# A change to a kernel

A Trainium2 kernel in raw Bass. Each change is traced through the code before it is run; then its result is given, and at the end why.

## The inputs

From the reference program:

~~~python
kernel_name = 'mk_decoder_preln_d1_seqx_r8_b2b85b'
~~~

The reference program's inputs, by name, type and shape:

~~~text
x: float32 [32, 56, 256]
ctx_2048: float32 [32, 1500, 256]
mask_BxS2_ik0: int32 [32, 1500]
L0_attn_W_kvd: float32 [256, 64]
L0_attn_b_kvd: float32 [64]
L0_attn_W_ku: float32 [64, 2048]
L0_attn_b_ku: float32 [2048]
L0_attn_W_vu: float32 [64, 2048]
L0_attn_b_vu: float32 [2048]
L0_attn_W_kr: float32 [64, 1024]
L0_attn_b_kr: float32 [1024]
L0_attn_W_qd: float32 [256, 192]
L0_attn_b_qd: float32 [192]
L0_attn_W_qu: float32 [192, 2048]
L0_attn_b_qu: float32 [2048]
L0_attn_W_qr: float32 [192, 1024]
L0_attn_b_qr: float32 [1024]
L0_attn_W_o: float32 [2048, 256]
L0_attn_b_o: float32 [256]
L0_xattn_Wq: float32 [256, 256]
L0_xattn_bq: float32 [256]
L0_xattn_Wk: float32 [256, 256]
L0_xattn_bk: float32 [256]
L0_xattn_Wv: float32 [256, 256]
L0_xattn_bv: float32 [256]
L0_xattn_Wo: float32 [256, 256]
L0_xattn_bo: float32 [256]
L0_xattn_ln_gamma: float32 [256]
L0_xattn_ln_beta: float32 [256]
L0_xattn_residual_scale: float32 []
L0_ffn_w_gating: float32 [2, 256, 1024]
L0_ffn_w_linear: float32 [1024, 256]
~~~

## The kernel

This version passes the check below. Parts that the changes do not touch are left out, as marked.

~~~python
from contextlib import ExitStack
import numpy as np
import concourse.bass as bass
from concourse import mybir
F32 = mybir.dt.float32
F32R = mybir.dt.float32r
BF16 = mybir.dt.bfloat16
FP8 = mybir.dt.float8e4
I32 = mybir.dt.int32
ACT = mybir.ActivationFunctionType
ALU = mybir.AluOpType
AX_X = mybir.AxisListType.X
P = 128
B, S, H = 32, 56, 256
KT = H // P
PAIRS = B // 2
T = 2 * S
SUP = 4
PPS = PAIRS // SUP
N = PPS * T
NH = 16
HD, RD, KVC, QC = 128, 64, 64, 192
HR = RD // 2
A_SCALE = 1.0 / float(np.sqrt(HD + RD))
QUADS = NH // 4
# ... lines 26 to 30 left out
CL = 1500
TK = 125
TILES = CL // TK
CHUNKS = 3
CK = CL // CHUNKS
TPC = CK // TK
XD = H // NH
# ... lines 38 to 43 stand in the diff
F = 1024
# ... lines 45 to 48 left out
WCH = 1024
WSTART = 3
def build(nc, d, out):
    with ExitStack() as ctx:
        banks = ctx.enter_context(nc.psum_tensor("banks", [P, 8, 512], F32))
        bank = [banks[:, i, :] for i in range(8)]
        X = ctx.enter_context(nc.sbuf_tensor("X", [T, PAIRS, H], F32))
        ident = ctx.enter_context(nc.sbuf_tensor("ident", [P, P], F32))
        MV2 = ctx.enter_context(nc.sbuf_tensor("MV2", [T, PAIRS, 2], F32))
        latent_attention(nc, d, (bank, X, (MV2,), ident, banks))
        MV3 = ctx.enter_context(nc.sbuf_tensor("MV3", [T, PAIRS, 2], F32))
        WG8 = ctx.enter_context(nc.sbuf_tensor("WG8", [P, 2 * KT * F], BF16))
        WL8 = ctx.enter_context(nc.sbuf_tensor("WL8", [P, FT * H], BF16))
        mem = (bank, X, (MV2, MV3, WG8, WL8), ident, banks)
# ... lines 63 to 65 left out
    def sb(name, shape, dt=F32):
        return stack.enter_context(nc.sbuf_tensor(f"{tag}_{name}", shape, dt))
    def sem(name):
        return stack.enter_context(nc.semaphore(f"{tag}_{name}"))
# ... lines 70 to 100 left out
        for kt in range(KT):
# ... lines 102 to 110 left out
        s, kt = n // KT, n % KT
# ... lines 112 to 114 left out
    bank, X, ffm, ident, banks = mem
    with ExitStack() as stack:
        sb, sem = tools(nc, stack, "la")
        WD = sb("WD", [P, KT, H])
        bD = sb("bD", [P, 2])
        Aq = [[sb(f"Aq{i}{part}", [P, NH, P], F32R) for i in range(2)] for part in ("high", "low")]
# ... lines 121 to 123 left out
        WKR = [sb(f"WKR{part}", [P, NH * RD], F32R) for part in ("high", "low")]
        AqS = [[sb(f"AqS{i}{part}", [P, NH * RD], F32R) for i in range(2)] for part in ("high", "low")]
        WKS = [sb(f"WKS{part}", [P, NH * RD], F32R) for part in ("high", "low")]
# ... lines 127 to 139 left out
    bank, X, ffm, ident, banks = mem
# ... lines 141 to 143 left out
        sb, sem = tools(nc, stack, "fw")
# ... lines 145 to 148 left out
        WO = sb("WO", [P, NH, H])
        BQU = sb("BQU", [P, NH])
        BVU = sb("BVU", [P, NH])
        BO = sb("BO", [T, H])
        PROD = sb("PROD", [P, NH])
        ONES = sb("ONES", [P, T])
# ... lines 155 to 301 left out
    bank, X, ffm, ident, banks = mem
    XT, WD, bD, Aq, AqS, U, BQ, CC, WKR, WKS, BKR, BQS, BKS, WVO, OB, COS, SIN, MASK = la
    S_BANK, T_BANK, Z_BANK, O_BANK = 4, 5, 6, 7
# ... lines 305 to 313 left out
        sb, sem = tools(nc, stack, "ll")
        C = [sb(f"C{i}", [P, NR]) for i in range(2)]
        CP = [[sb(f"C{i}{part}", [P, NR], F32R) for i in range(2)] for part in ("high", "low")]
# ... lines 317 to 340 left out
        cqs_ready, mc_ready, s_done, s_masked, max_ready, nmax_ready = (sem(s) for s in ("cqs_ready", "mc_ready", "s_done", "s_masked", "max_ready", "nmax_ready"))
        exp_done, rsum_ready, pn_ready, t_done, pt_ready = (sem(s) for s in ("exp_done", "rsum_ready", "pn_ready", "t_done", "pt_ready"))
        z_done, z_ready, o_done, o_read, x_added = (sem(s) for s in ("z_done", "z_ready", "o_done", "o_read", "x_added"))
# ... lines 344 to 363 left out
                def split_products(dst, stationary, moving, tiles):
                    for n, i in enumerate(tiles):
                        for a, c in ((0, 0), (0, 1), (1, 0)):
                            mm = nc.tensor.matmul(dst, stationary(a, i), moving(c, i), start=(n == 0 and a == c),
                                                  stop=(n == len(tiles) - 1 and a == 1))
                    return mm
# ... lines 370 to 412 left out
                def scores(par, u, k):
                    p, j = k // QUADS, k % QUADS
                    for q in range(4):
                        h = 4 * j + q
                        mm = nc.tensor.matmul(bank[S_BANK][0:T, q * T:(q + 1) * T], Q[1 - par][:, h, p * T:(p + 1) * T],
                                              K[1 - par][:, h, p * T:(p + 1) * T], start=True, stop=True)
                    mm.then_inc(s_done, 1)
# ... lines 420 to 424 left out
                def values(par, u, k):
                    pe.wait_ge(pt_ready, u + 1)
                    for half in range(2):
                        mm = nc.tensor.matmul(bank[Z_BANK][half * KVC:(half + 1) * KVC, 0:2 * T],
                                              KV[par][:, k // QUADS, :], PT[k % 2][:, half::2, :], start=True, stop=True)
                    mm.then_inc(z_done, 1)
# ... lines 431 to 670 left out
                def keys(r, par, k):
                    pool.wait_ge(tile_read, r * READS + place(k, 4) - 1)
                    add_sines(K[par], k, KR, r * 2 * NH + 4 * k + 2)
# ... lines 674 to 690 left out
def cross_attention(nc, d, mem):
    bank, X, ffm, ident, banks = mem
    with ExitStack() as stack:
        sb, sem = tools(nc, stack, "xa")
        WO = sb("WO", [P, KT, H])
        WK, WV = ([sb(f"{w}{part}", [P, KT, H], F32R) for part in ("high", "low")] for w in ("WK", "WV"))
        bq, bk, bv = (sb(b, [P, KT]) for b in ("bq", "bk", "bv"))
        BO = sb("BO", [T, H])
        RS = sb("RS", [T, 1])
        GAM, BET = sb("GAM", [T, H]), sb("BET", [T, H])
        QT = [sb(f"QT{part}", [P, KT, B * S], F32R) for part in ("high", "low")]
        D4 = sb("D4", [P, 4])
        D2 = sb("D2", [P, 2])
        SCL = sb("SCL", [TK, B * TILES])
# ... lines 705 to 716 stand in the diff
        sb, sem = tools(nc, stack, "xq")
        XN = sb("XN", [T, PAIRS, H])
        XT = sb("XT", [P, KT, B * S])
        WQ, WK0, WV0 = (sb(w, [P, KT, H]) for w in ("WQ", "WK0", "WV0"))
        MI = sb("MI", [TK, B * TILES], I32)
        MF = sb("MF", [TK, B * TILES])
        AT = sb("AT", [TK, B * TILES])
        RS0 = sb("RS0", [T, 1])
        BO0 = sb("BO0", [T, H])
        MV2, _MV3, WG8, WL8 = ffm
# ... lines 727 to 733 stand in the diff
        xn_ready, turned, bank_read = sem("xn_ready"), sem("turned"), sem("bank_read")
        q_done, q_high, q_read = sem("q_done"), sem("q_high"), sem("q_read")
        mask_step, rs_step, high_ready, low_ready = sem("mask_step"), sem("rs_step"), sem("high_ready"), sem("low_ready")
        with nc.Block() as block:
            @block.sync
            def _(sp):
                for tile, name in ((WQ, "Wq"), (WK0, "Wk"), (WV0, "Wv"), (WO, "Wo")):
                    sp.dma_start(tile[:, :, :], d[name].rearrange("(k p) n -> p k n", p=P)).then_inc(w_in, 16)
                for tile, name in ((bq, "bq"), (bk, "bk"), (bv, "bv"), (BO0, "bo"), (RS0, "rs"), (D4, "diag4"), (D2, "diag2"),
                                   (GAM, "gamma"), (BET, "beta")):
# ... lines 744 to 750 left out
            def _(dve):
                def clamp_chunk(c):
                    src, _dst, at = chunks[c]
                    dve.wait_ge(wg_in if src is WR else wl_in, 16)
                    nc.vector.tensor_scalar(TF[c][:, :], src[:, at], FP8_MAX, -FP8_MAX, ALU.min, ALU.max, saturate=False)
                    dve.wait_ge(wq_half, c + 1)
                    nc.vector.tensor_scalar(CF[c][:, :], HF[c][:, :], FP8_MAX / 2, -FP8_MAX / 2, ALU.min, ALU.max).then_inc(wq_clamped, 1)
# ... lines 758 to 764 stand in the diff
                    normalize(nc, n2, XN[:, g, :], X, g).then_inc(xn_ready, 1)
                dve.wait_ge(w_in, 16 * 13)
                nc.vector.tensor_scalar(RS[:, :], RS0[:, :], 0.0, RS_MAX, ALU.max, ALU.min).then_inc(rs_step, 1)
                dve.wait_ge(rs_step, 1)
                nc.vector.tensor_scalar(BO[:, :], BO0[:, :], RS[:, 0:1], None, ALU.mult).then_inc(rs_step, 1)
                for n in range(SUP * KT):
                    s, m = n // KT, n % KT
                    at = slice(s * N, (s + 1) * N)
# ... lines 773 to 784 left out
            def _(pool):
# ... lines 786 to 790 left out
                nc.gpsimd.tensor_scalar(SCL[:, :], AT[:, :], 1.0 / float(np.sqrt(XD)), None, ALU.mult).then_inc(mask_step, 1)
                nc.gpsimd.tensor_scalar(BIA[:, :], AT[:, :], CLIP, -CLIP, ALU.mult, ALU.add).then_inc(mask_step, 1)
                for i, (parts, whole) in enumerate(((WK, WK0), (WV, WV0))):
                    pool.wait_ge(high_ready, i + 1)
# ... lines 795 to 801 stand in the diff
                    src, _dst, at = chunks[c]
                    act.wait_ge(wg_in if src is WR else wl_in, 16)
                    nc.scalar.activation(HF[c][:, :], src[:, at], ACT.Copy, scale=0.5, saturate=False).then_inc(wq_half, 1)
# ... lines 805 to 807 left out
                for parts, whole in ((WK, WK0), (WV, WV0)):
                    nc.scalar.activation(parts[0][:, :, :], whole[:, :, :], ACT.Copy).then_inc(high_ready, 1)
                for n in range(SUP * KT):
                    s, m = n // KT, n % KT
                    act.wait_ge(q_done, n + 1)
                    nc.scalar.activation(QT[0][:, m, s * N:(s + 1) * N], bank[4 + n % 4][:, 0:N], ACT.Identity,
                                         bias=bq[:, m:m + 1]).then_inc(q_high, 1)
                    if n >= WSTART:
                        half_chunk(n - WSTART)
# ... lines 817 to 824 stand in the diff
                pe.wait_ge(w_in, 16 * 13)
                for n in range(SUP * KT):
# ... lines 827 to 830 left out
                    for kt in range(KT):
# ... lines 832 to 854 stand in the diff
        OM = sb("OM", [P, KT, S])
        DM = sb("DM", [P, KT, S])
        OR = sb("OR", [P, KT, S])
        DR = sb("DR", [P, KT, S])
        DE = sb("DE", [P, KT, S])
        RD_ = sb("RD", [P, KT, S])
        CR = sb("CR", [P, KT, S])
        CN = sb("CN", [P, KT, T])
        _MV2, MV3, _WG8, _WL8 = ffm
        DL = sb("DL", [T, H])
        DS, DMV, DV, DLN, DR_ = (sb(f"dn_{n}", [T, w]) for n, w in (("stats", 6), ("mv", 2), ("var", 1), ("log", 1), ("rstd", 1)))
        NS, NMV = sb("n3_stats", [T, 6]), sb("n3_mv", [T, 2])
# ... lines 867 to 873 stand in the diff
        pv_done, den_done, o_half, o_read, d_half, d_read, post = (
            sem(s) for s in ("pv_done", "den_done", "o_half", "o_read", "d_half", "d_read", "post"))
# ... lines 876 to 882 stand in the diff
        def pairs(eng, body):
            body(0, True, False)
            with eng.Fori(1, PAIRS - 1) as g:
                body(g, False, False)
# ... lines 887 to 905 stand in the diff
                nc.gpsimd.memset(ONES[:, :], 1.0).then_inc(ones_ready, 1)
                pool.wait_ge(ones_ready, 1)
                def add_delta(g):
                    pool.wait_ge(dn_ready, g + 1)
                    nc.gpsimd.tensor_tensor(DL[:, :], DL[:, :], GAM[:, :], ALU.mult).then_inc(affine, 1)
                    pool.wait_ge(affine, g * 2 + 1)
                    nc.gpsimd.tensor_tensor(DL[:, :], DL[:, :], BET[:, :], ALU.add).then_inc(affine, 1)
                    pool.wait_ge(affine, g * 2 + 2)
# ... lines 914 to 1032 stand in the diff
                def delta_rstd(g):
                    act.wait_ge(dn_var, g + 1)
# ... lines 1035 to 1113 stand in the diff
                    else:
                        dve.wait_ge(post, b * POST + 3)
                        nc.vector.tensor_tensor(CN[:, :, j * S:(j + 1) * S], CR[:, :, :], bv[:, :].unsqueeze(2).to_broadcast([P, KT, S]),
# ... lines 1117 to 1123 stand in the diff
                    dve.wait_ge(of, g + 1)
                def delta_step(g, i):
                    if i == 0:
                        nc.vector.bn_stats(DS[:, :], DL[:, :]).then_inc(dn_stats, 1)
                    elif i == 1:
                        nc.vector.bn_aggr(DMV[:, :], DS[:, :]).then_inc(dn_aggregated, 1)
                    elif i == 2:
                        nc.vector.tensor_scalar(DV[:, :], DMV[:, 1:2], EPS, None, ALU.add).then_inc(dn_var, 1)
                    elif i == 3:
                        nc.vector.tensor_scalar(DL[:, :], DL[:, :], DMV[:, 0:1], DR_[:, 0:1], ALU.subtract, ALU.mult).then_inc(dn_ready, 1)
                    elif i == 4:
                        nc.vector.bn_stats(NS[:, :].unsqueeze(1), X[:, bass.ds(g, 1), :]).then_inc(n3_stats, 1)
                    elif i == 5:
                        nc.vector.bn_aggr(NMV[:, :], NS[:, :]).then_inc(n3_aggregated, 1)
# ... lines 1138 to 1181 stand in the diff
                    await_step(PAIRS - 1, step)
                    delta_step(PAIRS - 1, step)
def feed_forward(nc, d, mem, out):
    bank, X, ffm, ident, banks = mem
    with ExitStack() as stack:
        sb, sem = tools(nc, stack, "ff")
# ... lines 1188 to 1195 left out
        with nc.Block() as block:
            @block.scalar
            def _(act):
# ... lines 1199 to 1201 left out
                for n in range(SUP * KT):
                    s, kt = n // KT, n % KT
# ... lines 1204 to 1364 left out
    rows = np.arange(T)
    seen = (rows[:, None] // S == rows[None, :] // S) & (rows[None, :] <= rows[:, None])
    part = np.arange(P)
# ... lines 1368 to 1383 left out
    la, xa, ff = "L0_attn_", "L0_xattn_", "L0_ffn_"
# ... lines 1385 to 1410 left out
~~~

## The check

Each version is built for the chip and then run in the instruction-level simulator with its race detector on. The run must end, and the outputs must be finite and agree with the reference within bounds. A version can fail by a data race, a semaphore race, a deadlock, NaN or inf, wrong values, a read of memory that it has not written, or a refusal by the build. The simulator fills memory that was never written with NaN and refuses most reads of bytes that still belong to an earlier tile. The race detector takes semaphore waits and drains, with what follows from them, as order. Queue order serves between TensorE's matmuls and transposes, except in the row-tile case below; on another engine it does not order a compute instruction's write after an earlier compute instruction's read, whatever the distance. It also counts as data races, when nothing orders them, two engines on one PSUM bank and 32-partition quadrant, reads included; two matmuls from different row tiles of one tiling mode into one bank and quadrant; and two Pool instructions in which different Q7 cores both read or both write the same 16 partitions, the cores being counted from each operand's start partition. A wait on an engine's compute instruction covers its earlier compute instructions. Most reads of SBUF or PSUM bytes last written under another tensor's name are refused, padding included.

## Change 1, to the kernel above

~~~diff
--- before.py
+++ after.py
@@ -38,6 +38,7 @@
 HPT = P // XD
 QW = HPT * S
 PR = 4
+MADE = 5
 CLIP = 50.0
 E_HI, E_LO = float(np.exp(np.float64(CLIP))), float(np.exp(np.float64(-CLIP)))
 RS_MAX = 0.3
@@ -705,12 +706,12 @@
         BIA = sb("BIA", [TK, B * TILES])
         xa = (WK, WV, WO, bk, bv, BO, RS, GAM, BET, QT, D4, D2, SCL, BIA)
         CTX = sb("CTX", [P, KT, CL])
-        CH0 = sb("CH0", [P, KT, CL], F32R)
-        cross_queries(nc, d, mem, xa, bq, CTX, CH0)
-        cross_loop(nc, d, mem, xa, CTX, CH0)
+        CH, CW = (sb(name, [P, KT, CL], F32R) for name in ("CH", "CW"))
+        cross_queries(nc, d, mem, xa, bq, CTX, CH, CW)
+        cross_loop(nc, d, mem, xa, CTX, CH, CW)
 def context_piece(tile, i):
     return tile[:, i % KT, (i // KT) * CK:(i // KT + 1) * CK]
-def cross_queries(nc, d, mem, xa, bq, CTX, CH0):
+def cross_queries(nc, d, mem, xa, bq, CTX, CH, CW):
     bank, X, ffm, ident, banks = mem
     WK, WV, WO, bk, bv, BO, RS, GAM, BET, QT, D4, D2, SCL, BIA = xa
     with ExitStack() as stack:
@@ -727,7 +728,7 @@
         WR, WL = sb("WR", [P, 2 * KT * F]), sb("WL", [P, FT * H])
         chunks = [(src, dst, slice(c * WCH, (c + 1) * WCH)) for src, dst, n in ((WR, WG8, 2 * KT * F), (WL, WL8, FT * H)) for c in range(n // WCH)]
         HF, TF = ([sb(f"{n}{i}", [P, WCH], FP8) for i in range(len(chunks))] for n in ("HF", "TF"))
-        CF, DF = ([sb(f"{n}{i}", [P, WCH], BF16) for i in range(len(chunks))] for n in ("CF", "DF"))
+        CF = [sb(f"CF{i}", [P, WCH], BF16) for i in range(len(chunks))]
         wg_in, wl_in, wq_half, wq_clamped, wq_rest, wq_ready = sem("wg_in"), sem("wl_in"), sem("wq_half"), sem("wq_clamped"), sem("wq_rest"), sem("wq_ready")
         n2 = dict(norm_buffers(sb, sem, "n2"), mv=MV2)
         w_in, mask_in, ctx_in, ctx_high = sem("w_in"), sem("mask_in"), sem("ctx_in"), sem("ctx_high")
@@ -758,7 +759,7 @@
                 def finish_chunk(c):
                     _src, dst, at = chunks[c]
                     dve.wait_ge(wq_rest, c + 1)
-                    nc.vector.scalar_tensor_tensor(out=dst[:, at], in0=DF[c][:, :], scalar=2.0, in1=TF[c][:, :],
+                    nc.vector.scalar_tensor_tensor(out=dst[:, at], in0=CF[c][:, :], scalar=2.0, in1=TF[c][:, :],
                                                    op0=ALU.mult, op1=ALU.add).then_inc(wq_ready, 1)
                 norm_scales(nc, dve, n2)
                 for g in range(PAIRS):
@@ -795,7 +796,10 @@
                     nc.gpsimd.tensor_tensor(parts[1][:, :, :], whole[:, :, :], parts[0][:, :, :], ALU.subtract).then_inc(low_ready, 1)
                 for c in range(len(chunks)):
                     pool.wait_ge(wq_clamped, c + 1)
-                    nc.gpsimd.tensor_tensor(DF[c][:, :], HF[c][:, :], CF[c][:, :], ALU.subtract).then_inc(wq_rest, 1)
+                    nc.gpsimd.tensor_tensor(CF[c][:, :], HF[c][:, :], CF[c][:, :], ALU.subtract).then_inc(wq_rest, 1)
+                for i in range(MADE):
+                    pool.wait_ge(ctx_high, i + 1)
+                    nc.gpsimd.tensor_tensor(context_piece(CW, i), context_piece(CTX, i), context_piece(CH, i), ALU.subtract)
             @block.scalar
             def _(act):
                 def half_chunk(c):
@@ -817,8 +821,8 @@
                 for c in range(SUP * KT - WSTART, len(chunks)):
                     half_chunk(c)
                 act.wait_ge(ctx_in, 16)
-                for i in range(CHUNKS * KT):
-                    nc.scalar.activation(context_piece(CH0, i), context_piece(CTX, i), ACT.Copy).then_inc(ctx_high, 1)
+                for i in range(MADE):
+                    nc.scalar.activation(context_piece(CH, i), context_piece(CTX, i), ACT.Copy).then_inc(ctx_high, 1)
             @block.tensor
             def _(pe):
                 transpose_rows(nc, pe, XN, ident, bank, xn_ready, bank_read, turned)
@@ -832,23 +836,22 @@
                         mm = nc.tensor.matmul(bank[4 + n % 4][:, 0:N], WQ[:, kt, m * P:(m + 1) * P], XT[:, kt, s * N:(s + 1) * N],
                                               start=(kt == 0), stop=(kt == KT - 1))
                     mm.then_inc(q_done, 1)
-def cross_loop(nc, d, mem, xa, CTX, CH0):
+def cross_loop(nc, d, mem, xa, CTX, CH, CW):
     bank, X, ffm, ident, banks = mem
     WK, WV, WO, bk, bv, BO, RS, GAM, BET, QT, D4, D2, SCL, BIA = xa
-    V_BANK, O_BANK, D_BANK = (4, 5), 6, 7
-    KEY_BANK = (4, 5, 0, 1, 2, 3)
-    KS = CHUNKS * KT
+    V_BANK, O_BANK, K_BANK = (4, 5), 6, 7
+    STEPS = CHUNKS * KT
+    ALL = B * STEPS
     AC = TILES - 1
-    LAG = 2
+    K_AHEAD, C_AHEAD = 3, MADE
+    PROJECT, NORM = 3, {4: (0, 1), 5: (2,), 7: (3,), 10: (4, 5), 11: (6,)}
     with ExitStack() as stack:
         sb, sem = tools(nc, stack, "xl")
-        CH = [CH0, sb("CH1", [P, KT, CL], F32R)]
-        CW = [sb(f"CW{i}", [P, KT, CL], F32R) for i in range(2)]
-        KQ = sb("KQ", [P, QUADS, CL], F32R)
+        KX = [sb(f"KX{part}", [P, KT, CL], F32R) for part in ("high", "low")]
         V = [sb(f"V{i}", [TK, H]) for i in range(PR)]
         PB = [sb(f"PB{i}", [TK, KT, QW]) for i in range(PR)]
         ACC = [sb(f"ACC{i}", [TK, KT, QW]) for i in range(2)]
-        QB = [[sb(f"QB{i}{part}", [P, QUADS, 4, S], F32R) for part in ("high", "low")] for i in range(2)]
+        QB = [[sb(f"QB{i}{part}", [P, KT, 4, S], F32R) for part in ("high", "low")] for i in range(2)]
         SCB = [sb(f"SCB{i}", [TK, TILES]) for i in range(2)]
         BIB = [sb(f"BIB{i}", [TK, TILES]) for i in range(2)]
         ONES = sb("ONES", [TK, 32])
@@ -867,7 +870,7 @@
         dn_stats, dn_aggregated, dn_var, dn_log, dn_rstd = (sem(f"dn_{n}") for n in ("stats", "aggregated", "var", "log", "rstd"))
         dn_ready, affine, x_added = sem("dn_ready"), sem("affine"), sem("x_added")
         n3_stats, n3_aggregated, n3_kept = sem("n3_stats"), sem("n3_aggregated"), sem("n3_kept")
-        ctx_in, ctx_high, ctx_low = sem("ctx_in"), sem("ctx_high"), sem("ctx_low")
+        ctx_in, ctx_high, ctx_low = [sem(f"ctx_in{c}") for c in range(CHUNKS)], sem("ctx_high"), sem("ctx_low")
         kh_ready = sem("kh_ready")
         k_done, k_ready, v_done, v_ready = sem("k_done"), sem("k_ready"), sem("v_done"), sem("v_ready")
         s_done, exp_done, clipped, summed = sem("s_done"), sem("exp_done"), sem("clipped"), sem("summed")
@@ -876,7 +879,7 @@
         cn_ready, delta_done, delta_ready = sem("cn_ready"), sem("delta_done"), sem("delta_ready")
         qb_ready, mb_ready, ones_ready = sem("qb_ready"), sem("mb_ready"), sem("ones_ready")
         DELTA_STEPS = 7
-        QB_STEPS = 2 * 2 * 2 * KT
+        QB_STEPS = 2
         POST = 3
         PAIR_COLS = 2 * S
         GROUPS = 4
@@ -887,19 +890,21 @@
             body(PAIRS - 1, False, True)
         def half_rows(half):
             return slice(half * 64, (half + 1) * 64)
-        def piece_at(t):
-            return t - 2 if 2 <= t < 2 + KS else None
+        def more(last, s, ahead):
+            return not last or s + ahead < 2 * STEPS
         with nc.Block() as block:
             @block.sync
             def _(sp):
-                def load(b):
-                    return sp.dma_start(CTX[:, :, :], d["ctxT"][bass.ds(b, 1), :, :].rearrange("b (k p) n -> p (b k) n", p=P))
                 def pair(g, first, last):
-                    for j in range(2):
-                        b = g * 2 + j + 1
-                        if not (last and j == 1):
-                            sp.wait_ge(ctx_low, b * KS)
-                            load(b).then_inc(ctx_in, 16)
+                    for k in range(2 * CHUNKS):
+                        q = CHUNKS + k
+                        c = q % CHUNKS
+                        if last and q >= 2 * CHUNKS:
+                            continue
+                        if not first or KT * (q - CHUNKS + 1) > C_AHEAD:
+                            sp.wait_ge(ctx_low, g * 2 * STEPS + KT * (q - CHUNKS + 1) - C_AHEAD)
+                        src = d["ctxT"][bass.ds(g * 2 + q // CHUNKS, 1), :, c * CK:(c + 1) * CK].rearrange("b (k p) n -> p (b k) n", p=P)
+                        sp.dma_start(CTX[:, :, c * CK:(c + 1) * CK], src).then_inc(ctx_in[c], 16)
                 pairs(sp, pair)
             @block.gpsimd
             def _(pool):
@@ -914,119 +919,144 @@
                     xg = X[:, bass.ds(g, 1), :]
                     nc.gpsimd.tensor_tensor(xg, xg, DL[:, :].unsqueeze(1), ALU.add).then_inc(x_added, 1)
                     pool.wait_ge(x_added, g + 1)
-                def low_pieces(b, j, made=False):
-                    for i in range(KS):
-                        if not made:
-                            pool.wait_ge(ctx_high, (b - 1) * KS + i + 1)
-                        nc.gpsimd.tensor_tensor(context_piece(CW[j], i), context_piece(CTX, i), context_piece(CH[j], i), ALU.subtract).then_inc(ctx_low, 1)
-                    pool.wait_ge(ctx_low, b * KS + KS)
+                def spread_queries(g, j, b):
+                    for part in range(2):
+                        q = QT[part][:, :, bass.ds(g * T + j * S, S)]
+                        nc.gpsimd.tensor_tensor(
+                            QB[j][part][:, :, :, :], q.unsqueeze(2).to_broadcast([P, KT, 4, S]),
+                            D4[:, :].unsqueeze(1).unsqueeze(3).to_broadcast([P, KT, 4, S]), ALU.mult).then_inc(qb_ready, 1)
+                    pool.wait_ge(qb_ready, b * QB_STEPS + QB_STEPS)
+                def mask_columns(g, j, b):
+                    at = bass.ds(g * 2 * TILES + j * TILES, TILES)
+                    nc.gpsimd.tensor_copy(SCB[j][:, :], SCL[:, at])
+                    nc.gpsimd.tensor_copy(BIB[j][:, :], BIA[:, at]).then_inc(mb_ready, 1)
+                    pool.wait_ge(mb_ready, b + 1)
                 def pair(g, first, last):
-                    for j in range(2):
+                    for s in range(2 * STEPS):
+                        j, u = s // STEPS, s % STEPS
                         b = g * 2 + j
-                        if not first:
-                            pool.wait_ge(s_done, g * 2 * TILES - 2 * TILES + (j + 1) * TILES)
-                            pool.wait_ge(exp_done, g * 2 * TILES - 2 * TILES + (j + 1) * TILES)
-                        for half in range(2):
-                            src = half_rows(half)
-                            for part in range(2):
-                                q = QT[part][src, :, bass.ds(g * T + j * S, S)]
-                                for to in range(2):
-                                    for kt in range(KT):
-                                        nc.gpsimd.tensor_tensor(
-                                            QB[j][part][half_rows(to), 2 * kt + half, :, :], q[:, kt, :].unsqueeze(1).to_broadcast([64, 4, S]),
-                                            D4[src, :].unsqueeze(2).to_broadcast([64, 4, S]), ALU.mult).then_inc(qb_ready, 1)
-                        pool.wait_ge(qb_ready, b * QB_STEPS + QB_STEPS)
-                        at = bass.ds(g * 2 * TILES + j * TILES, TILES)
-                        nc.gpsimd.tensor_copy(SCB[j][:, :], SCL[:, at])
-                        nc.gpsimd.tensor_copy(BIB[j][:, :], BIA[:, at]).then_inc(mb_ready, 1)
-                        pool.wait_ge(mb_ready, b + 1)
-                    low_pieces(g * 2 + 1, 1)
-                    if not first:
-                        add_delta(g - 1)
-                    if not last:
-                        low_pieces(g * 2 + 2, 0)
-                low_pieces(0, 0, made=True)
+                        ng, nj = (g, 1) if j == 0 else (g + 1, 0)
+                        if more(last, s, C_AHEAD):
+                            i = (s + C_AHEAD) % STEPS
+                            pool.wait_ge(ctx_high, g * 2 * STEPS + s + 1)
+                            nc.gpsimd.tensor_tensor(context_piece(CW, i), context_piece(CTX, i), context_piece(CH, i), ALU.subtract).then_inc(ctx_low, 1)
+                        if not (last and j == 1):
+                            if u == 1:
+                                if not (first and j == 0):
+                                    pool.wait_ge(s_done, b * TILES)
+                                spread_queries(ng, nj, b + 1)
+                            if u == 2:
+                                if not (first and j == 0):
+                                    pool.wait_ge(exp_done, b * TILES)
+                                mask_columns(ng, nj, b + 1)
+                        if s == 8 and not first:
+                            add_delta(g - 1)
+                spread_queries(0, 0, 0)
+                mask_columns(0, 0, 0)
                 pairs(pool, pair)
                 add_delta(PAIRS - 1)
             @block.tensor
             def _(pe):
-                def values_product(n, t):
-                    pe.wait_ge(clipped, n + 1)
-                    pe.wait_ge(v_ready, n + 1)
+                def split_products(dst, stationary, moving):
                     for kt in range(KT):
-                        for c in range(GROUPS):
-                            mm = nc.tensor.matmul(
-                                bank[O_BANK][c * 32:(c + 1) * 32, kt * PAIR_COLS:(kt + 1) * PAIR_COLS],
-                                V[t % PR][:, kt * P + c * 32:kt * P + (c + 1) * 32],
-                                PB[t % PR][:, kt, c * PAIR_COLS:(c + 1) * PAIR_COLS],
-                                start=(t == 0 and kt == 0), stop=(t == TILES - 1), skip_group_check=True)
+                        for a, c in ((0, 0), (0, 1), (1, 0)):
+                            mm = nc.tensor.matmul(dst, stationary(a, kt), moving(c, kt), start=(kt == 0 and a == c),
+                                                  stop=(kt == KT - 1 and a == 1))
+                    return mm
+                ctx_parts = (CH, CW)
+                def keys(p, i):
+                    c, m = i // KT, i % KT
+                    split_products(bank[K_BANK][:, 0:CK], lambda a, kt: WK[a][:, kt, m * P:(m + 1) * P],
+                                   lambda a, kt: ctx_parts[a][:, kt, c * CK:(c + 1) * CK]).then_inc(k_done, 1)
+                def values(n, u, early=False):
+                    for i in range(2):
+                        t = 2 * u + i
+                        if not early:
+                            pe.wait_ge(v_ready, n * 2 + i - 1)
+                        split_products(bank[V_BANK[i]][0:TK, 0:H], lambda a, kt: ctx_parts[a][:, kt, t * TK:(t + 1) * TK],
+                                       lambda a, kt: WV[a][:, kt, :]).then_inc(v_done, 1)
+                def scores(n, j, u, early):
+                    if u % 2 == 0:
+                        pe.wait_ge(k_ready, n + 2)
+                    for i in range(2):
+                        t = 2 * u + i
+                        if not early:
+                            pe.wait_ge(exp_done, n * 2 + i - 1)
+                        for m in range(KT):
+                            for a, c in ((0, 0), (0, 1), (1, 0)):
+                                for half in range(2):
+                                    rows = half_rows(half)
+                                    mm = nc.tensor.matmul(bank[2 * i + half][0:TK, m * 4 * S:(m + 1) * 4 * S],
+                                                          KX[a][rows, m, t * TK:(t + 1) * TK], QB[j][c][rows, m, :, :],
+                                                          start=(a == c), stop=(a == 1))
+                        mm.then_inc(s_done, 1)
+                def pair_columns(c, kt):
+                    return slice((2 * kt + c % 2) * PAIR_COLS, (2 * kt + c % 2 + 1) * PAIR_COLS)
+                def values_product(n, u):
+                    pe.wait_ge(v_ready, n * 2 + 2)
+                    for i in range(2):
+                        t = 2 * u + i
+                        pe.wait_ge(clipped, n * 2 + i + 1)
+                        for kt in range(KT):
+                            for c in range(GROUPS):
+                                mm = nc.tensor.matmul(
+                                    bank[O_BANK][c * 32:(c + 1) * 32, kt * PAIR_COLS:(kt + 1) * PAIR_COLS],
+                                    V[t % PR][:, kt * P + c * 32:kt * P + (c + 1) * 32],
+                                    PB[t % PR][:, c // 2, pair_columns(c, kt)],
+                                    start=(t == 0 and kt == 0), stop=(t == TILES - 1), skip_group_check=True)
                     mm.then_inc(pv_done, 1)
                 def denominators(b, j):
                     pe.wait_ge(summed, b * AC + AC)
                     for kt in range(KT):
                         for c in range(GROUPS):
                             mm = nc.tensor.matmul(
-                                bank[D_BANK][c * 32:(c + 1) * 32, kt * PAIR_COLS:(kt + 1) * PAIR_COLS], ONES[:, :],
-                                ACC[j][:, kt, c * PAIR_COLS:(c + 1) * PAIR_COLS], start=True, stop=True, skip_group_check=True)
+                                bank[O_BANK][c * 32:(c + 1) * 32, (KT + kt) * PAIR_COLS:(KT + kt + 1) * PAIR_COLS], ONES[:, :],
+                                ACC[j][:, c // 2, pair_columns(c, kt)], start=True, stop=True, skip_group_check=True)
                     mm.then_inc(den_done, 1)
                 def project(g):
                     pe.wait_ge(cn_ready, g * 2 + 2)
                     for kt in range(KT):
-                        mm = nc.tensor.matmul(bank[D_BANK][0:T, 0:H], CN[:, kt, :], WO[:, kt, :], start=(kt == 0), stop=(kt == KT - 1))
+                        mm = nc.tensor.matmul(bank[K_BANK][0:T, 0:H], CN[:, kt, :], WO[:, kt, :], start=(kt == 0), stop=(kt == KT - 1))
                     mm.then_inc(delta_done, 1)
-                def split_products(dst, stationary, moving):
-                    for kt in range(KT):
-                        for a, c in ((0, 0), (0, 1), (1, 0)):
-                            mm = nc.tensor.matmul(dst, stationary(a, kt), moving(c, kt), start=(kt == 0 and a == c),
-                                                  stop=(kt == KT - 1 and a == 1))
-                    return mm
                 def pair(g, first, last):
-                    for j in range(2):
+                    for s in range(2 * STEPS):
+                        j, u = s // STEPS, s % STEPS
+                        n = g * 2 * STEPS + s
                         b = g * 2 + j
-                        n0 = g * 2 * TILES + j * TILES
-                        ctx_parts = (CH[j], CW[j])
-                        before = not (first and j == 0)
-                        for i in range(KS):
-                            c, m = i // KT, i % KT
-                            if before:
-                                pe.wait_ge(v_ready, n0 - 1 + i) if i < 2 else pe.wait_ge(exp_done, n0 - 2 + i // 2)
-                            if m == 0:
-                                pe.wait_ge(ctx_low, b * KS + (c + 1) * KT)
-                            split_products(bank[KEY_BANK[i]][:, 0:CK], lambda a, kt: WK[a][:, kt, m * P:(m + 1) * P],
-                                           lambda a, kt: ctx_parts[a][:, kt, c * CK:(c + 1) * CK]).then_inc(k_done, 1)
-                            if before and i in (1, 3):
-                                t = TILES - LAG + i // 2
-                                values_product(n0 - TILES + t, t)
-                        pe.wait_ge(qb_ready, b * QB_STEPS + QB_STEPS)
-                        for t in range(TILES):
-                            n = n0 + t
-                            vb = bank[V_BANK[t % 2]]
-                            pe.wait_ge(k_ready, b * KS + t + 1) if t < 2 else pe.wait_ge(v_ready, n - 1)
-                            split_products(vb[0:TK, 0:H], lambda a, kt: ctx_parts[a][:, kt, t * TK:(t + 1) * TK],
-                                           lambda a, kt: WV[a][:, kt, :]).then_inc(v_done, 1)
-                            if t >= 2 or before:
-                                pe.wait_ge(exp_done, n - 1)
-                            if t < 2:
-                                pe.wait_ge(k_ready, b * KS + KT * (t + 2))
-                            for quad in range(QUADS):
-                                for part in range(2):
-                                    mm = nc.tensor.matmul(bank[2 * (t % 2) + quad // 2][0:TK, (quad % 2) * 4 * S:(quad % 2 + 1) * 4 * S],
-                                                          KQ[:, quad, t * TK:(t + 1) * TK], QB[j][part][:, quad, :, :],
-                                                          start=(part == 0), stop=(part == 1))
-                            mm.then_inc(s_done, 1)
-                            if t == 2 and before:
+                        if u == 0:
+                            pe.wait_ge(qb_ready, b * QB_STEPS + QB_STEPS)
+                        scores(n, j, u, first and s == 0)
+                        if not (first and s == 0):
+                            pu = (u - 1) % STEPS
+                            if pu == 0 and not (first and j == 0):
+                                pe.wait_ge(d_read, b)
+                            values_product(n - 1, pu)
+                            if pu == STEPS - 1:
                                 denominators(b - 1, 1 - j)
-                            if t >= LAG:
-                                if t == LAG and before:
-                                    pe.wait_ge(o_read, b)
-                                values_product(n - LAG, t - LAG)
-                            if t == 9 and j == 0 and not first:
-                                project(g - 1)
+                        if s == PROJECT and not first:
+                            pe.wait_ge(k_ready, n + K_AHEAD)
+                            project(g - 1)
+                        if more(last, s, 1):
+                            values(n + 1, (u + 1) % STEPS)
+                        if more(last, s, K_AHEAD):
+                            pe.wait_ge(k_ready, n + K_AHEAD)
+                            if s == PROJECT and not first:
+                                pe.wait_ge(delta_ready, g)
+                            i = (s + K_AHEAD) % STEPS
+                            if i % KT == 0:
+                                pe.wait_ge(ctx_low, n + K_AHEAD + KT - C_AHEAD)
+                            keys(n + K_AHEAD, i)
                 pe.wait_ge(ones_ready, 1)
+                for p in range(K_AHEAD):
+                    if p:
+                        pe.wait_ge(k_ready, p)
+                    keys(p, p)
+                    if p == 1:
+                        values(0, 0, early=True)
                 pairs(pe, pair)
-                for t in range(TILES - LAG, TILES):
-                    values_product((B - 1) * TILES + t, t)
+                values_product(ALL - 1, STEPS - 1)
                 denominators(B - 1, 1)
+                pe.wait_ge(k_ready, ALL)
                 project(PAIRS - 1)
             @block.scalar
             def _(act):
@@ -1035,79 +1065,96 @@
                     nc.scalar.activation(DLN[:, :], DV[:, :], ACT.Ln).then_inc(dn_log, 1)
                     act.wait_ge(dn_log, g + 1)
                     nc.scalar.activation(DR_[:, :], DLN[:, :], ACT.Exp, scale=-0.5).then_inc(dn_rstd, 1)
-                def high_piece(b, j, i):
-                    return nc.scalar.activation(context_piece(CH[j], i), context_piece(CTX, i), ACT.Copy).then_inc(ctx_high, 1)
+                def keys_high(p, i):
+                    c, m = i // KT, i % KT
+                    act.wait_ge(k_done, p + 1)
+                    nc.scalar.activation(KX[0][:, m, c * CK:(c + 1) * CK], bank[K_BANK][:, 0:CK], ACT.Identity,
+                                         bias=bk[:, m:m + 1]).then_inc(kh_ready, 1)
+                def values_out(n, u, early=False):
+                    if not early:
+                        act.wait_ge(pv_done, n - 1)
+                    for i in range(2):
+                        act.wait_ge(v_done, n * 2 + i + 1)
+                        nc.scalar.activation(V[(2 * u + i) % PR][:, :], bank[V_BANK[i]][0:TK, 0:H], ACT.Copy).then_inc(v_ready, 1)
                 def pair(g, first, last):
-                    for j in range(2):
+                    for s in range(2 * STEPS):
+                        j, u = s // STEPS, s % STEPS
+                        n = g * 2 * STEPS + s
                         b = g * 2 + j
-                        for i in range(KS):
-                            c, m = i // KT, i % KT
-                            act.wait_ge(k_done, b * KS + i + 1)
-                            for half in range(2):
-                                rows = half_rows(half)
-                                nc.scalar.activation(KQ[rows, 2 * m + half, c * CK:(c + 1) * CK], bank[KEY_BANK[i]][rows, 0:CK], ACT.Identity,
-                                                     bias=bk[rows, m:m + 1]).then_inc(kh_ready, 1)
-                        act.wait_ge(mb_ready, b + 1)
-                        for t in range(TILES):
-                            n = g * 2 * TILES + j * TILES + t
-                            act.wait_ge(v_done, n + 1)
-                            nc.scalar.activation(V[t % PR][:, :], bank[V_BANK[t % 2]][0:TK, 0:H], ACT.Copy).then_inc(v_ready, 1)
-                            act.wait_ge(s_done, n + 1)
-                            if t >= PR:
-                                act.wait_ge(pv_done, n - PR + 1)
-                                act.wait_ge(summed, b * AC + max(1, t - PR))
-                            elif not (first and j == 0):
-                                act.wait_ge(pv_done, n - PR + 1)
-                                act.wait_ge(summed, (b - 1) * AC + TILES - PR + t)
-                            sb0 = 2 * (t % 2)
-                            nc.scalar.activation(PB[t % PR][:, :, :], banks[0:TK, sb0:sb0 + KT, 0:QW], ACT.Exp,
+                        if u == 0:
+                            act.wait_ge(mb_ready, b + 1)
+                        for i in range(2):
+                            t = 2 * u + i
+                            act.wait_ge(s_done, n * 2 + i + 1)
+                            if not (first and s < 2):
+                                act.wait_ge(pv_done, n - 1)
+                                if t >= PR:
+                                    act.wait_ge(summed, b * AC + max(1, t - PR))
+                                else:
+                                    act.wait_ge(summed, (b - 1) * AC + TILES - PR + t)
+                            nc.scalar.activation(PB[t % PR][:, :, :], banks[0:TK, 2 * i:2 * i + KT, 0:QW], ACT.Exp,
                                                  scale=SCB[j][:, t:t + 1], bias=BIB[j][:, t:t + 1]).then_inc(exp_done, 1)
-                            i = piece_at(t)
-                            if i is not None and not (last and j == 1):
-                                if i == 0:
-                                    act.wait_ge(ctx_in, b * 16 + 16)
-                                high_piece(b + 1, 1 - j, i)
-                            if t == 3 and j == 1 and not first:
-                                delta_rstd(g - 1)
+                        if more(last, s, 1):
+                            values_out(n + 1, (u + 1) % STEPS, first and s == 0)
+                        if more(last, s, C_AHEAD):
+                            i = (s + C_AHEAD) % STEPS
+                            if i % KT == 0:
+                                act.wait_ge(ctx_in[i // KT], (g * 2 + (s + C_AHEAD) // STEPS) * 16)
+                            nc.scalar.activation(context_piece(CH, i), context_piece(CTX, i), ACT.Copy).then_inc(ctx_high, 1)
+                        if more(last, s, K_AHEAD):
+                            keys_high(n + K_AHEAD, (s + K_AHEAD) % STEPS)
+                        if s == 6 and not first:
+                            delta_rstd(g - 1)
+                nc.scalar.preload_act_table_set("natural_log_exp_and_others")
+                for p in range(K_AHEAD):
+                    keys_high(p, p)
+                    if p == 1:
+                        values_out(0, 0, early=True)
                 pairs(act, pair)
                 delta_rstd(PAIRS - 1)
             @block.vector
             def _(dve):
-                def clip(n, t):
-                    dve.wait_ge(exp_done, n + 1)
+                def clip(n, i, t):
+                    dve.wait_ge(exp_done, n * 2 + i + 1)
                     pt = PB[t % PR][:, :, :]
                     nc.vector.tensor_scalar(pt, pt, E_HI, E_LO, ALU.min, ALU.max).then_inc(clipped, 1)
-                def add_tile(b, j, n, t):
+                def add_tile(b, j, n, i, t):
                     if t >= 1:
-                        dve.wait_ge(clipped, n + 1)
+                        dve.wait_ge(clipped, n * 2 + i + 1)
                         if t > 1:
                             dve.wait_ge(summed, b * AC + t - 1)
                         prev = PB[0] if t == 1 else ACC[j]
                         nc.vector.tensor_tensor(ACC[j][:, :, :], prev[:, :, :], PB[t % PR][:, :, :], ALU.add).then_inc(summed, 1)
+                def keys_low(p, i):
+                    c, m = i // KT, i % KT
+                    at = slice(c * CK, (c + 1) * CK)
+                    dve.wait_ge(kh_ready, p + 1)
+                    nc.vector.scalar_tensor_tensor(out=KX[1][:, m, at], in0=bank[K_BANK][:, 0:CK], scalar=bk[:, m:m + 1],
+                                                   in1=KX[0][:, m, at], op0=ALU.add, op1=ALU.subtract).then_inc(k_ready, 1)
+                def by_head(at):
+                    return bank[O_BANK][:, at:at + KT * PAIR_COLS].rearrange("p (k h s) -> p k h s", k=KT, h=2)
                 def read_output(b):
-                    dve.wait_ge(pv_done, b * TILES + TILES)
-                    src = bank[O_BANK][:, 0:KT * PAIR_COLS].rearrange("p (k h s) -> p k h s", k=KT, h=2)
+                    src = by_head(0)
+                    dve.wait_ge(pv_done, b * STEPS + STEPS)
+                    dve.wait_ge(den_done, b + 1)
                     nc.vector.tensor_scalar(OM[:, :, :], src[:, :, 0, :], D2[:, 0:1], None, ALU.mult).then_inc(o_half, 1)
                     dve.wait_ge(o_half, b + 1)
                     nc.vector.scalar_tensor_tensor(out=OR[:, :, :], in0=src[:, :, 1, :], scalar=D2[:, 1:2], in1=OM[:, :, :],
                                                    op0=ALU.mult, op1=ALU.add).then_inc(o_read, 1)
+                    src = by_head(KT * PAIR_COLS)
+                    nc.vector.tensor_scalar(DM[:, :, :], src[:, :, 0, :], D2[:, 0:1], None, ALU.mult).then_inc(d_half, 1)
+                    dve.wait_ge(d_half, b + 1)
+                    nc.vector.scalar_tensor_tensor(out=DR[:, :, :], in0=src[:, :, 1, :], scalar=D2[:, 1:2], in1=DM[:, :, :],
+                                                   op0=ALU.mult, op1=ALU.add).then_inc(d_read, 1)
                 def normalize_output(b, j, step):
-                    src = bank[D_BANK][:, 0:KT * PAIR_COLS].rearrange("p (k h s) -> p k h s", k=KT, h=2)
                     if step == 0:
-                        dve.wait_ge(den_done, b + 1)
-                        nc.vector.tensor_scalar(DM[:, :, :], src[:, :, 0, :], D2[:, 0:1], None, ALU.mult).then_inc(d_half, 1)
-                    elif step == 1:
-                        dve.wait_ge(d_half, b + 1)
-                        nc.vector.scalar_tensor_tensor(out=DR[:, :, :], in0=src[:, :, 1, :], scalar=D2[:, 1:2], in1=DM[:, :, :],
-                                                       op0=ALU.mult, op1=ALU.add).then_inc(d_read, 1)
-                    elif step == 2:
                         dve.wait_ge(d_read, b + 1)
                         nc.vector.scalar_tensor_tensor(out=DE[:, :, :], in0=DR[:, :, :], scalar=1e-8, in1=DR[:, :, :],
                                                        op0=ALU.mult, op1=ALU.add).then_inc(post, 1)
-                    elif step == 3:
+                    elif step == 1:
                         dve.wait_ge(post, b * POST + 1)
                         nc.vector.reciprocal(RD_[:, :, :], DE[:, :, :]).then_inc(post, 1)
-                    elif step == 4:
+                    elif step == 2:
                         dve.wait_ge(post, b * POST + 2)
                         dve.wait_ge(o_read, b + 1)
                         nc.vector.tensor_tensor(CR[:, :, :], OR[:, :, :], RD_[:, :, :], ALU.mult).then_inc(post, 1)
@@ -1117,7 +1164,7 @@
                                                 ALU.add).then_inc(cn_ready, 1)
                 def read_delta(g):
                     dve.wait_ge(delta_done, g + 1)
-                    nc.vector.scalar_tensor_tensor(out=DL[:, :], in0=bank[D_BANK][0:T, 0:H], scalar=RS[:, 0:1], in1=BO[:, :],
+                    nc.vector.scalar_tensor_tensor(out=DL[:, :], in0=bank[K_BANK][0:T, 0:H], scalar=RS[:, 0:1], in1=BO[:, :],
                                                    op0=ALU.mult, op1=ALU.add).then_inc(delta_ready, 1)
                 def await_step(g, i):
                     of = (delta_ready, dn_stats, dn_aggregated, dn_rstd, x_added, n3_stats, n3_aggregated)[i]
@@ -1138,44 +1185,43 @@
                     else:
                         nc.vector.tensor_copy(MV3[:, bass.ds(g, 1), :], NMV[:, :].unsqueeze(1)).then_inc(n3_kept, 1)
                 def pair(g, first, last):
-                    for j in range(2):
+                    for s in range(2 * STEPS):
+                        j, u = s // STEPS, s % STEPS
+                        n = g * 2 * STEPS + s
                         b = g * 2 + j
-                        n0 = g * 2 * TILES + j * TILES
                         before = not (first and j == 0)
-                        for i in range(KS):
-                            c, m = i // KT, i % KT
-                            if before and i in (0, 2):
-                                t = TILES - LAG + i // 2
-                                clip(n0 - TILES + t, t)
-                            at = slice(c * CK, (c + 1) * CK)
-                            for half in range(2):
-                                rows, quad = half_rows(half), 2 * m + half
-                                dve.wait_ge(kh_ready, b * KS * 2 + 2 * i + half + 1)
-                                mm = nc.vector.scalar_tensor_tensor(out=KQ[half_rows(1 - half), quad, at], in0=bank[KEY_BANK[i]][rows, 0:CK],
-                                                                    scalar=bk[rows, m:m + 1], in1=KQ[rows, quad, at], op0=ALU.add, op1=ALU.subtract)
-                            mm.then_inc(k_ready, 1)
-                        if before:
-                            for t in range(TILES - LAG, TILES):
-                                add_tile(b - 1, 1 - j, n0 - TILES + t, t)
+                        norm = NORM.get(s, ()) if not first else ()
+                        if norm:
+                            await_step(g - 1, norm[0])
+                        clip(n, 0, 2 * u)
+                        add_tile(b, j, n, 0, 2 * u)
+                        if before and u == 0:
                             read_output(b - 1)
-                        for t in range(TILES - LAG):
-                            step = {(1, 0): 0, (1, 1): 1, (1, 2): 2, (1, 4): 3, (1, 7): 4, (1, 8): 5, (1, 9): 6}.get((j, t))
-                            if step is not None and not first:
-                                await_step(g - 1, step)
-                            clip(n0 + t, t)
-                            if 3 <= t < 9 and before:
-                                normalize_output(b - 1, 1 - j, t - 3)
-                            if t == 9 and j == 0 and not first:
-                                read_delta(g - 1)
-                            if step is not None and not first:
-                                delta_step(g - 1, step)
-                            add_tile(b, j, n0 + t, t)
+                        if before and u == 1:
+                            normalize_output(b - 1, 1 - j, 0)
+                        if before and u == 2:
+                            normalize_output(b - 1, 1 - j, 2)
+                        if s == PROJECT and not first:
+                            read_delta(g - 1)
+                        if norm:
+                            delta_step(g - 1, norm[0])
+                        if len(norm) > 1:
+                            await_step(g - 1, norm[1])
+                        clip(n, 1, 2 * u + 1)
+                        add_tile(b, j, n, 1, 2 * u + 1)
+                        if before and u == 1:
+                            normalize_output(b - 1, 1 - j, 1)
+                        if before and u == 2:
+                            normalize_output(b - 1, 1 - j, 3)
+                        if len(norm) > 1:
+                            delta_step(g - 1, norm[1])
+                        if more(last, s, K_AHEAD):
+                            keys_low(n + K_AHEAD, (s + K_AHEAD) % STEPS)
+                for p in range(K_AHEAD):
+                    keys_low(p, p)
                 pairs(dve, pair)
-                for t in range(TILES - LAG, TILES):
-                    clip((B - 1) * TILES + t, t)
-                    add_tile(B - 1, 1, (B - 1) * TILES + t, t)
                 read_output(B - 1)
-                for step in range(6):
+                for step in range(4):
                     normalize_output(B - 1, 1, step)
                 read_delta(PAIRS - 1)
                 for step in range(DELTA_STEPS):
~~~

### Trace

1. Hunks in order:
   - `MADE = 5` is added. `CH`, `CW` (F32R, [P,2,1500]) become outer buffers. `DF` goes and `CF` is updated in place. Pool makes 5 low pieces in `cross_queries`, and ACT makes 5 high pieces there.
   - `cross_loop` banks: scores 0–3, V 4/5, outputs and denominators 6, keys and delta 7. `KX` replaces `KQ`, and `QB` becomes [P,2,4,56].
   - `ctx_in` becomes three semaphores, `QB_STEPS` becomes 2, and loads go per chunk.
   - Pool, PE, ACT and DVE are rewritten into 12 steps a pair, two tiles a step. `NORM` re-places the delta steps.

2. Space. `cross_queries` gains 12000 B a partition (`CW`). It loses `DF`: the 4096 columns of `WR` give 4 chunks, and `WL` gives 2 if FT is F//P=8, so 6×2048=12288 B. In the loop, `CH1`, two `CW` and `KQ` (60000 B) give way to `KX` (24000 B) plus the outer 12000 B. Neither place grows.

3. `CF` in place. DVE writes it before `wq_clamped`, Pool waits for that, and DVE reads it after `wq_rest`. It is elementwise at equal addresses. Pool's new waits on `ctx_high` end its queue, after every `wq_rest`, and ACT's last copies need only `ctx_in`. No cycle.

4. Context supply. Prologue pieces are 0..4. ACT at step n makes piece n+5, and Pool waits `ctx_high` n+1. So piece p≥5 has `ctx_low` count p-4. Keys of even piece n+3 need pieces up to n+4, count n; the wait is n+3+2-5=n. At s=1 that is piece 5, count 1. At s=7 of the last pair it is 187, and Pool's total is 15*12+7=187. Prologue `keys(2)` needs pieces 2 and 3, both made.

5. CTX reload. For g=0, q=3 and q=4 skip the wait, and pieces 0–3 were consumed in the earlier block. q=5 waits for `ctx_low` 1 (piece 5). q=6 waits for 3 (piece 7). For g=1, q=3 waits for 9 (piece 13). ACT at s=1 waits for `ctx_in[0]` 16 and at s=7 for 32. One load is in flight per semaphore, since the next needs pieces cut from the last.

6. Does ACT overwrite `CH` under PE? Piece n+5 replaces n-1, whose chunk can serve values steps n-1 and n. ACT has just run `values_out(n+1)`, waiting for `v_done` (n+1)*2+2. This covers values(n) and its keys. Pool's read of the old piece is behind the `ctx_low` wait on PE. Pool's write to `CW` follows `ctx_high`, so the same order holds.

7. Key bank 7. PE writes it, ACT reads after `k_done`, DVE after `kh_ready`, and the next keys wait for `k_ready` n+3. At s=3 `project` sits between: `k_ready` n+3 before it, `delta_ready` g after. Its `cn_ready` is 2g, given by DVE at s=2. DVE's `read_delta` comes before `keys_low` of s=3, so no cycle. `KX` piece n+3 was last read by scores no later than n-2, and ACT has `s_done` 2n+2.

8. Scores. At u even `k_ready` n+2 covers pieces n and n+1, one chunk for two steps. Row tiles 0–63 and 64–127 could collide in a bank, but the output is `bank[2 * i + half]`, so each bank has one row tile. The m=1 start comes after the m=0 group has stopped. `s_done` sits on the last matmul; matmuls complete in program order, as the Trainium skill's tensor engine page (TensorE: Matmul & The Clock Gate) states, so half 0 is covered. PE's wait `exp_done` 2n+i-1 covers the previous exp of that bank pair.

9. Layout. `PB[half]` holds column (m*4+h)*S for head 8m+4half+h. Group c of V, block kt, is heads 8kt+2c and the next: half c//2, columns (2kt+c%2)*112. `pair_columns` gives that. `QB` uses D4 on its own partitions; the old code also indexed D4 by source row. D4's builder is left out, but its use per half is unchanged. Operands have three free dims at most.

10. Bank 6. O takes columns 0–223, denominators 224–447. Their `start=True` clears bits over the bank, as the Trainium skill's PSUM page says, not data. `denominators` follows the last product of the batch, so no open sum is lost. The next t=0 product starts with kt=0 and finds kt=1's bits clear. Does PE write while DVE reads? DVE first waits for `den_done` b+1; PE waits for `d_read` b before the next batch's product. At u=0 DVE reads batch b-1, and PE needs it at u=1.

11. PB and V. The exp of t waits for `pv_done` n-1 (step n-2) and `summed`: t=4→1, t=11→7, t=0→(b-1)*11+8, t=3→+11. Each matches tile t-4. `values_out(n+1)` waits for `pv_done` n, so the V slot of step n-1 is free. V banks wait for `v_ready` 2n+i-1. The first `values(1)` needs 1 and 2, given by the prologue copies.

12. Could the four queues stall? At step n PE needs clips of n-1, ACT needs products of n-2 and then n-1, and DVE needs exps of n and keys n+3. PE reaches all of these from DVE work of n-1, except `delta_ready`, already traced. The prologue orders (keys 0, keys 1, values 0, keys 2) agree on PE and ACT. At the tail `k_ready` 192 equals the number of keys, and `cn_ready` 32 comes from DVE's four last steps.

13. QB, masks, delta. The write of `QB[nj]` at u=1 waits for `s_done` 12b, the end of batch b-1. Masks wait for `exp_done` 12b. Delta: steps 0 and 1 at s=4, 2 at s=5, ACT rstd at s=6, step 3 at s=7, Pool add at s=8, steps 4 and 5 at s=10, 6 at s=11. Each await has an earlier producer. The next write of `DL` follows `x_added`.

14. DVE scratch. `OM` and `DM` are rewritten after their own `o_read` and `d_read` have been waited for. `ACC[j]` at t=1 follows `read_output(b-1)`, and the `den_done` wait of batch b-2 is earlier still. In CN, the j=0 half is written at s=8, after `delta_done`.

15. `preload_act_table_set` is a builder call with no other use in the printed lines; the Trainium skill confirms only that the named set holds exp and ln. No printed line refuses it. The F32R matmuls on 64 rows use legal starts 0 and 64.

16. No fault was found. The riskiest access is ACT's overwrite of `CH` while values products may still read it; `act.wait_ge(v_done, n * 2 + i + 1)` in `values_out(n+1)` closes it. The bank 6 reuse is closed by `pe.wait_ge(d_read, b)`. What remains is builder behaviour with the preload and the half-row tiles. The forecast is a pass.

Verdict before the run: it passes the check (chance of passing: 80 in 100).

### Result

The version passed the check. It also gave the right result on a Trainium2 chip.

## Why change 1 passed

A near version failed with a semaphore race:

~~~text
SemaphoreRace: Activation (I-8255) waits for semaphore $189 xl_ctx_in >= 16, which can be met by SP (I-5249) (incremented it to 16) and also by SP (I-5252) (incremented it to 48): on hardware the wait may pass after either.
~~~

From that version to this one:

~~~diff
--- before.py
+++ after.py
@@ -871,5 +871,5 @@
         dn_ready, affine, x_added = sem("dn_ready"), sem("affine"), sem("x_added")
         n3_stats, n3_aggregated, n3_kept = sem("n3_stats"), sem("n3_aggregated"), sem("n3_kept")
-        ctx_in, ctx_high, ctx_low = sem("ctx_in"), sem("ctx_high"), sem("ctx_low")
+        ctx_in, ctx_high, ctx_low = [sem(f"ctx_in{c}") for c in range(CHUNKS)], sem("ctx_high"), sem("ctx_low")
         kh_ready = sem("kh_ready")
         k_done, k_ready, v_done, v_ready = sem("k_done"), sem("k_ready"), sem("v_done"), sem("v_ready")
@@ -905,5 +905,5 @@
                             sp.wait_ge(ctx_low, g * 2 * STEPS + KT * (q - CHUNKS + 1) - C_AHEAD)
                         src = d["ctxT"][bass.ds(g * 2 + q // CHUNKS, 1), :, c * CK:(c + 1) * CK].rearrange("b (k p) n -> p (b k) n", p=P)
-                        sp.dma_start(CTX[:, :, c * CK:(c + 1) * CK], src).then_inc(ctx_in, 16)
+                        sp.dma_start(CTX[:, :, c * CK:(c + 1) * CK], src).then_inc(ctx_in[c], 16)
                 pairs(sp, pair)
             @block.gpsimd
@@ -1100,5 +1100,5 @@
                             i = (s + C_AHEAD) % STEPS
                             if i % KT == 0:
-                                act.wait_ge(ctx_in, (g * 2 * STEPS + s + 1) * 8)
+                                act.wait_ge(ctx_in[i // KT], (g * 2 + (s + C_AHEAD) // STEPS) * 16)
                             nc.scalar.activation(context_piece(CH, i), context_piece(CTX, i), ACT.Copy).then_inc(ctx_high, 1)
                         if more(last, s, K_AHEAD):
~~~

The place that could most easily break is the reload of `CTX` in three chunk loads. In the first pair q=3 and q=4 are issued without a wait. q=5 waits only for `ctx_low` 1, which belongs to piece 5. ACT makes piece 5 at s=0, before its first `ctx_in` wait at s=1. All three loads can therefore be in flight at once.

The near version counted them all on one `ctx_in`, at 16, 32 and 48, and ACT waited for 16 at s=1. The message names increments to 16 and to 48 as both able to meet that wait. That they are the q=3 and q=5 loads is likely.

With `.then_inc(ctx_in[c], 16)` and a wait on `ctx_in[i // KT]`, only loads of one chunk share a count. Those are kept apart by `ctx_low`. The next load of chunk 0, q=6, waits for 3, hence for piece 7, which was cut from the previous load after ACT saw 16. In the next pair, q=3 waits for 9, hence for piece 13.

The message reflects the rule that an increment which a wait does not count must be ordered after that wait or after the increments it counts. The Trainium skill's DMA page gives the hardware side: a DMA's engines finish independently, so two loads in flight on one semaphore can fill its count early.

The trace in hindsight. The forecast was right. Step 5 decided it: it found which loads skip the wait, then closed the risk with "One load is in flight per semaphore, since the next needs pieces cut from the last". The recount gives the same values: `ctx_low` 1, 3 and 9, `ctx_in[0]` 16 and 32. Step 9 leaned on the left-out builder of D4, and step 15 guessed that the builder accepts the preload; the pass settles both for this kernel. Step 2 took FT, which is left out, as 8. Step 16 named the `CH` overwrite as the riskiest access, which its quoted line does close; the near version broke at the loads of step 5.

To carry over. When one load is split into several DMAs, list which of them can be in flight together before the first wait on their semaphore. Where two of those count on the same one, check that each wait on it counts both, or that the uncounted one is ordered after the wait or after the increments it counts.
